# A change to a kernel

A Trainium2 kernel in Tile for eight cores. Each change is traced through the code before it is run; then its result is given, and at the end why.

## The inputs

From the reference program:

~~~python
kernel_name = 'mk_decoder_preln_d1_seqx_r2_b698ed'
~~~

The reference program's inputs, by name, type and shape, before any split over the cores:

~~~text
x: bfloat16 [8, 224, 512]
ctx_1024: bfloat16 [8, 750, 512]
L0_attn_Wq: bfloat16 [512, 512]
L0_attn_Wk: bfloat16 [512, 512]
L0_attn_Wv: bfloat16 [512, 512]
L0_attn_Wo: bfloat16 [512, 512]
L0_attn_G1: bfloat16 [512, 32]
L0_attn_G2: bfloat16 [32, 512]
L0_attn_gamma: bfloat16 [512]
L0_attn_beta: bfloat16 [512]
L0_attn_theta: bfloat16 [16, 1, 32]
L0_xattn_w_q: bfloat16 [512, 512]
L0_xattn_w_kv: bfloat16 [512, 1024]
L0_xattn_w_proj: bfloat16 [512, 512]
L0_xattn_w_rel: bfloat16 [1, 16]
L0_ffn_w_gate: bfloat16 [2048, 512]
L0_ffn_w_up: bfloat16 [2048, 512]
L0_ffn_w_down: bfloat16 [512, 2048]
~~~

## The kernel

This version passes the check below.

~~~python
import contextlib
import math
import numpy as np
import ml_dtypes
from concourse import mybir
from concourse.libnrt import PhysicalAddress, get_dma_mask_from_physical, logical_to_physical_core_id
ALL = ("core_a", "core_b", "hbm")
GROUP = [list(range(8))]
BF = mybir.dt.bfloat16
F16 = mybir.dt.float16
F32 = mybir.dt.float32
I32 = mybir.dt.int32
AF = mybir.ActivationFunctionType
OP = mybir.AluOpType
AX = mybir.AxisListType
MAGIC = 12582912.0
NT = 112
SUM_LO, SUM_HI = 1e-20, 1e20
BIAS_SPAN = 80.0
def to_first(arm, rank):
    first = arm.logical - arm.logical % 8
    src = logical_to_physical_core_id(first + rank, arm.node_id_4)
    dst = logical_to_physical_core_id(first, arm.node_id_4)
    return PhysicalAddress.from_phys(dst, node_id=arm.node_id_4), get_dma_mask_from_physical(src, dst)
def input_shard_spec():
    return {
        "x": (ALL, None, None),
        "ctx_1024": (ALL, None, None),
        "L0_ffn_w_gate": (ALL, None),
        "L0_ffn_w_up": (ALL, None),
        "L0_ffn_w_down": (None, ALL),
    }
def kernel(tc, ins, outs):
    build(tc, ins, outs, BIAS_SPAN)
def build(tc, ins, outs, bias_span):
    nc = tc.nc
    out = outs[0]
    A = {k[3:]: v for k, v in ins.items() if k.startswith("L0_")}
    bf16 = ml_dtypes.bfloat16
    jj = np.arange(750)
    aux_np = np.zeros((128, 768), np.float32)
    for r in range(4):
        aux_np[32 * r + 0, 0:750] = (jj // 256) * 256
        aux_np[32 * r + 1, 0:750] = jj % 256
        aux_np[32 * r + 2] = -1.0
    jx = np.zeros((128, 7), np.float32)
    jx[:, 0:6] = np.arange(768).reshape(6, 128).T
    jx[110:, 6] = -30000.0
    ident_t = nc.inline_tensor(np.eye(128).astype(bf16), name="ident_c")
    ident16_t = nc.inline_tensor(np.eye(128).astype(np.float16), name="identh_c")
    mm_, nn_ = np.arange(NT)[:, None], np.arange(NT)[None, :]
    mask_t = nc.inline_tensor(np.concatenate([np.ones((NT, NT)), mm_ <= nn_], 1).astype(bf16), name="mask_c")
    aux_t = nc.inline_tensor(aux_np.astype(bf16), name="aux_c")
    jidx_t = nc.inline_tensor(np.ascontiguousarray(jx, dtype=np.float32), name="jidx_c")
    st = contextlib.ExitStack()
    with st:
        P = st.enter_context(tc.sbuf_pool(name="keep", bufs=1))
        PA = st.enter_context(tc.psum_pool(name="psa", bufs=2))
        PB = st.enter_context(tc.psum_pool(name="psb", bufs=4))
        fst = contextlib.ExitStack()
        F = fst.enter_context(tc.sbuf_pool(name="fast", bufs=1))
        def psA(name):
            return PA.tile([128, 2, 512], F32, name=name, tag="A")
        def psB(name, shape=(128, 512), dt=F32):
            return PB.tile(list(shape), dt, name=name, tag="B")
        zer = F.tile([128, 512], BF, name="zer")
        nc.vector.memset(zer[:], 0.0)
        dum = F.tile([128, 1], F32, name="dum")
        nc.scalar.activation(dum[:], zer[:, 0:1], AF.Silu)
        mhalf = P.tile([128, 1], F32, name="mhalf")
        nc.gpsimd.memset(mhalf[:], -0.5)
        pos = F.tile([128, 224], F32, name="pos")
        nc.gpsimd.iota(pos[:], [[1, 224]], base=0, channel_multiplier=0, allow_small_or_imprecise_dtypes=True)
        x1nT = F.tile([128, 4, 2, 128], BF, name="x1nT")
        nc.vector.memset(x1nT[:, :, :, NT:128], 0.0)
        onesf = F.tile([128, 128], F32, name="onesf")
        nc.gpsimd.memset(onesf[:], 1.0)
        n1536 = P.tile([128, 1], F32, name="n1536")
        nc.gpsimd.memset(n1536[:], -1536.0)
        def dm(n, nm):
            ps = psA(f"dm{nm}")
            for i in range(n):
                nc.tensor.matmul(ps[:, i % 2, :], zer[:, 0:128], zer[:], start=True, stop=True)
        def warm(n, nm):
            for i in range(n):
                ps = psB(f"warm{nm}{i}")
                nc.tensor.matmul(ps[:], zer[:, 0:128], zer[:], start=True, stop=True)
        xs = [F.tile([NT, 512], BF, name=f"x{t}") for t in range(2)]
        for t in range(2):
            (nc.sync if t == 0 else nc.scalar).dma_start(out=xs[t][:], in_=ins["x"][0, t * NT:(t + 1) * NT, :])
        thb = F.tile([128, 4], BF, name="thb")
        nc.scalar.dma_start(out=thb[:], in_=A["attn_theta"][:, :, :].rearrange("h o d -> (h o d)").rearrange("(t p) -> p t", p=128))
        ident = P.tile([128, 128], BF, name="ident")
        nc.sync.dma_start(out=ident[:], in_=ident_t[:, :])
        def loadw(pool, name, ap, eng, **kw):
            w = pool.tile([128, ap.shape[0] // 128, ap.shape[1]], BF, name=name, **kw)
            eng.dma_start(out=w[:], in_=ap.rearrange("(k p) f -> p k f", p=128))
            return w
        wk = F.tile([128, 2, 4, 256], BF, name="wk", tag="w4", bufs=4)
        wq = F.tile([128, 2, 4, 256], BF, name="wq", tag="w4", bufs=4)
        for hf in range(2):
            for w, nm in ((wk, "attn_Wk"), (wq, "attn_Wq")):
                nc.sync.dma_start(out=w[:, hf, :, :], in_=A[nm][:, 256 * hf:256 * hf + 256].rearrange("(k p) f -> p k f", p=128))
        wv = loadw(F, "wv", A["attn_Wv"][:, :], nc.sync, tag="w4", bufs=4)
        mask = F.tile([NT, 2 * NT], BF, name="mask")
        nc.scalar.dma_start(out=mask[:], in_=mask_t[:, :])
        wrel = P.tile([128, 16], BF, name="wrel")
        nc.scalar.dma_start(out=wrel[:], in_=A["xattn_w_rel"][0, :].partition_broadcast(128))
        jidx = F.tile([128, 7], F32, name="jidx")
        nc.scalar.dma_start(out=jidx[:], in_=jidx_t[:, :])
        g1 = F.tile([128, 4, 128], BF, name="g1")
        nc.vector.memset(g1[:, :, 32:128], 0.0)
        nc.sync.dma_start(out=g1[:, :, 0:32], in_=A["attn_G1"][:, :].rearrange("(k p) f -> p k f", p=128))
        g2 = F.tile([128, 512], BF, name="g2")
        nc.vector.memset(g2[:], 0.0)
        nc.sync.dma_start(out=g2[0:32, :], in_=A["attn_G2"][:, :])
        ctxs = F.tile([128, 6, 512], BF, name="ctxs", tag="c6", bufs=2)
        nc.vector.memset(ctxs[96:128, 5, :], 0.0)
        nc.sync.dma_start(out=ctxs[:, 0:5, :], in_=ins["ctx_1024"][0, 0:640, :].rearrange("(k p) f -> p k f", p=128))
        nc.sync.dma_start(out=ctxs[0:110, 5, :], in_=ins["ctx_1024"][0, 640:750, :])
        wo = loadw(F, "wo", A["attn_Wo"][:, :], nc.sync, tag="w4", bufs=4)
        wkv = loadw(F, "wkv", A["xattn_w_kv"][:, :], nc.sync, tag="G8", bufs=2)
        gam = F.tile([NT, 512], BF, name="gam")
        bet = F.tile([NT, 512], BF, name="bet")
        nc.sync.dma_start(out=gam[:], in_=A["attn_gamma"][:].partition_broadcast(NT))
        nc.sync.dma_start(out=bet[:], in_=A["attn_beta"][:].partition_broadcast(NT))
        fw = [F.tile([128, 2, 512], BF, name="fwg", tag="fw", bufs=3), F.tile([128, 2, 512], BF, name="fwu", tag="fw", bufs=3), F.tile([128, 4, 256], BF, name="fwd", tag="fw", bufs=3)]
        for w, k in zip(fw, ("ffn_w_gate", "ffn_w_up", "ffn_w_down")):
            nc.sync.dma_start(out=w[:], in_=A[k][:, :].rearrange("(k p) f -> p k f", p=128))
        wxq = loadw(F, "wxq", A["xattn_w_q"][:, :], nc.sync, tag="w4", bufs=4)
        ident16 = P.tile([128, 128], F16, name="ident16")
        nc.sync.dma_start(out=ident16[:], in_=ident16_t[:, :])
        wxp = loadw(F, "wxp", A["xattn_w_proj"][:, :], nc.sync, tag="w4", bufs=4)
        def stats(pool, src, eps, nm):
            bs = pool.tile([NT, 6], F32, name="bs" + nm, tag="bs", bufs=2)
            nc.vector.bn_stats(bs[:], src)
            mv = pool.tile([NT, 2], F32, name="mv" + nm, tag="mv", bufs=2)
            nc.vector.bn_aggr(mv[:], bs[:])
            ve = pool.tile([NT, 1], F32, name="ve" + nm, tag="ve", bufs=2)
            nc.vector.tensor_scalar(out=ve[:], in0=mv[:, 1:2], scalar1=eps, scalar2=None, op0=OP.add)
            rs = pool.tile([NT, 1], F32, name="rs" + nm, tag="rs", bufs=2)
            nc.gpsimd.tensor_tensor(out=rs[:], in0=ve[:], in1=mhalf[0:NT, :], op=OP.pow)
            return mv, rs
        def normed(pool, src, eps, nm, dt=BF):
            mv, rs = stats(pool, src, eps, nm)
            xn = pool.tile([NT, 512], dt, name="xn" + nm, tag="s2" if dt == F32 else "xnb", bufs=4 if dt == F32 else 2)
            nc.vector.tensor_scalar(out=xn[:], in0=src, scalar1=mv[:, 0:1], scalar2=rs[:, 0:1], op0=OP.subtract, op1=OP.mult)
            return xn
        def padT(pool, name, **kw):
            xT = pool.tile([128, 4, 128], BF, name=name, **kw)
            if pool is not F:
                nc.gpsimd.memset(xT[:, :, NT:128], 0.0)
            return xT
        def transp(xT, xn, nm, idt=None, dt=BF, bias=None, act=False):
            pt = psB("pt" + nm, (128, 4, 128), dt)
            for k in range(4):
                nc.tensor.transpose(pt[:, k, 0:NT], xn[:, k * 128:(k + 1) * 128], (idt or ident)[0:NT, 0:NT])
            if bias is None:
                nc.vector.tensor_copy(xT, pt[:, :, 0:NT])
            elif act:
                nc.scalar.activation(xT, pt[:, :, 0:NT], AF.Identity, bias=n1536[:, 0:1])
            else:
                nc.vector.tensor_scalar(out=xT, in0=pt[:, :, 0:NT], scalar1=bias, scalar2=None, op0=OP.add)
        th = F.tile([128, 4], F32, name="th")
        turns = F.tile([128, 4, 224], F32, name="turns", tag="big4", bufs=3)
        frac = F.tile([128, 4, 224], F32, name="frac", tag="big4", bufs=3)
        half = F.tile([128, 4, 224], F32, name="half", tag="big4", bufs=3)
        sn = F.tile([128, 4, 224], BF, name="sn", tag="tr2", bufs=2)
        cs = F.tile([128, 4, 224], BF, name="cs", tag="tr2", bufs=2)
        with tc.manual_schedule(engines={mybir.EngineType.PE, mybir.EngineType.DVE, mybir.EngineType.Pool}):
            warm(9, "a")
            def turn(g):
                nc.gpsimd.tensor_scalar(out=turns[:, g, :], in0=pos[:], scalar1=th[:, g:g + 1], scalar2=1.0 / (2 * math.pi), op0=OP.mult, op1=OP.mult)
            def fracs(gp):
                gs = slice(2 * gp, 2 * gp + 2)
                nc.vector.tensor_scalar(out=frac[:, gs, :], in0=turns[:, gs, :], scalar1=MAGIC, scalar2=-MAGIC, op0=OP.add, op1=OP.add)
                nc.vector.tensor_tensor(out=frac[:, gs, :], in0=turns[:, gs, :], in1=frac[:, gs, :], op=OP.subtract)
            lnx = [stats(F, xs[t][:], 1e-5, f"a{t}") for t in range(2)]
            nc.gpsimd.tensor_copy(th[:], thb[:])
            for g in range(4):
                turn(g)
            xna = []
            for t in range(2):
                mv, rs = lnx[t]
                xn = F.tile([NT, 512], BF, name=f"xna{t}", tag="xnb", bufs=2)
                nc.vector.tensor_scalar(out=xn[:], in0=xs[t][:], scalar1=mv[:, 0:1], scalar2=rs[:, 0:1], op0=OP.subtract, op1=OP.mult)
                xna.append(xn)
            for t in range(2):
                transp(x1nT[:, :, t, 0:NT], xna[t], f"a{t}")
            warm(2, "c")
            fracs(0)
            fracs(1)
        def trig(gp):
            gs = slice(2 * gp, 2 * gp + 2)
            nc.scalar.activation(half[:, gs, :], frac[:, gs, :], AF.Sin, scale=math.pi)
            nc.scalar.activation(sn[:, gs, :], frac[:, gs, :], AF.Sin, scale=2 * math.pi * (1 - 1e-6))
            nc.vector.scalar_tensor_tensor(out=half[:, gs, :], in0=half[:, gs, :], scalar=-2.0, in1=half[:, gs, :], op0=OP.mult, op1=OP.mult)
            nc.vector.tensor_scalar(out=cs[:, gs, :], in0=half[:, gs, :], scalar1=1.0, scalar2=None, op0=OP.add)
        lr = {}
        def proj_kq(gp):
            for nm, w in (("k", wk), ("q", wq)):
                ps = psB(f"ps{nm}{gp}")
                for g2_ in range(2):
                    g = 2 * gp + g2_
                    for k in range(4):
                        nc.tensor.matmul(ps[:, g2_ * 224:g2_ * 224 + 224], w[:, gp, k, g2_ * 128:(g2_ + 1) * 128], x1nT[:, k, :, 0:NT], start=(k == 0), stop=(k == 3))
                s = F.tile([128, 2, 224], BF, name=f"{nm}raw{gp}", tag="raw", bufs=4)
                nc.scalar.activation(s[:].rearrange("p a n -> p (a n)"), ps[:, 0:448], AF.Silu)
                raws[nm, gp] = s
                yield
        raws = {}
        def lrpe(gp):
            for nm in "kq":
                for tn, tb in (("c", cs), ("s", sn)):
                    d = F.tile([128, 2, 224], BF, name=f"{nm}{tn}{gp}")
                    nc.vector.tensor_tensor(out=d[:], in0=raws[nm, gp][:], in1=tb[:, 2 * gp:2 * gp + 2, :], op=OP.mult)
                    lr[nm + tn, gp] = d
        vs = F.tile([NT, 2, 512], BF, name="vs")
        def proj_v():
            for t in range(2):
                vps = psB(f"vps{t}")
                for k in range(4):
                    nc.tensor.matmul(vps[:], x1nT[:, k, t, :], wv[:, k, :], start=(k == 0), stop=(k == 3))
                nc.scalar.copy(vs[:, t, :], vps[0:NT, :])
                yield
        th_g = F.tile([NT, 2, 512], F32, name="th_g", tag="big4", bufs=3)
        def gate():
            g1ps = psB("g1ps")
            for k in range(4):
                nc.tensor.matmul(g1ps[:, 0:256], g1[:, k, :], x1nT[:, k, :, :], start=(k == 0), stop=(k == 3))
            g1T = F.tile([128, 256], BF, name="g1T")
            nc.scalar.copy(g1T[:], g1ps[:, 0:256])
            yield
            for t in range(2):
                gps = psB(f"gps{t}")
                nc.tensor.matmul(gps[:], g1T[:, t * 128:(t + 1) * 128], g2[:], start=True, stop=True)
                nc.scalar.activation(th_g[:, t, :], gps[0:NT, :], AF.Tanh, scale=0.5)
                yield
        x1 = [P.tile([NT, 512], F32, name=f"x1_{t}") for t in range(2)]
        xb = x1
        QZ = [[F.tile([128, 2, 4, NT], BF, name=f"QZ{t}{hf}") for hf in range(2)] for t in range(2)]
        oTs = [padT(F, f"oT{t}") for t in range(2)]
        mode, warmth = [True], [False]
        def self_attn(t):
            oT = oTs[t]
            nq = slice(t * NT, (t + 1) * NT)
            mb = mask[:, NT - t * NT:].unsqueeze(1).to_broadcast([NT, 2, (t + 1) * NT])
            ets = {}
            for g in range(4):
                for pr in range(2):
                    ep = psA(f"ep{t}{g}{pr}")
                    for mt in range(t + 1):
                        for ci, cc_ in enumerate("cs"):
                            for i in range(2):
                                r = 2 * pr + i
                                rows = slice(32 * r, 32 * r + 32)
                                nc.tensor.matmul(ep[0:NT, i, mt * NT:(mt + 1) * NT], lr["k" + cc_, g // 2][rows, g % 2, mt * NT:(mt + 1) * NT], lr["q" + cc_, g // 2][rows, g % 2, nq], start=(ci == 0), stop=(ci == 1))
                    et = F.tile([NT, 2, (t + 1) * NT], BF, name=f"et{t}{g}{pr}", tag="et", bufs=8)
                    if t and mode[0]:
                        nc.scalar.copy(et[:, :, 0:NT], ep[0:NT, :, 0:NT])
                        nc.vector.tensor_tensor(out=et[:, :, NT:2 * NT], in0=ep[0:NT, :, NT:2 * NT], in1=mb[:, :, NT:2 * NT], op=OP.mult)
                    else:
                        nc.vector.tensor_tensor(out=et[:], in0=ep[0:NT, :, 0:(t + 1) * NT], in1=mb, op=OP.mult)
                    ets[g, pr] = et
                    yield
            ops = psB(f"ops{t}", (128, 4, NT))
            for g in range(4):
                for mt in range(t + 1):
                    for r in range(4):
                        h = 4 * g + r
                        nc.tensor.matmul(ops[32 * r:32 * r + 32, g, :], vs[:, mt, h * 32:h * 32 + 32], ets[g, r // 2][:, r % 2, mt * NT:(mt + 1) * NT], start=(mt == 0), stop=(mt == t), skip_group_check=True)
            if t:
                nc.scalar.copy(oT[:, :, 0:NT], ops[:])
            else:
                nc.vector.tensor_copy(oT[:, :, 0:NT], ops[:])
            yield
        x2nT = [padT(F, f"x2nT{t}") for t in range(2)]
        def wo_ln(t):
            wps = psB(f"wps{t}")
            for g in range(4):
                nc.tensor.matmul(wps[:], oTs[t][:, g, :], wo[:, g, :], start=(g == 0), stop=(g == 3))
            y2 = F.tile([NT, 512], F32, name=f"y2{t}", tag="s2", bufs=4)
            nc.vector.scalar_tensor_tensor(out=y2[:], in0=th_g[:, t, :], scalar=1.0, in1=wps[0:NT, :], op0=OP.add, op1=OP.mult)
            mv, rs = stats(F, y2[:], 4e-5, f"b{t}")
            yield
            nc.vector.scalar_tensor_tensor(out=y2[:], in0=y2[:], scalar=mv[:, 0:1], in1=gam[:], op0=OP.subtract, op1=OP.mult)
            nc.vector.scalar_tensor_tensor(out=x1[t][:], in0=y2[:], scalar=rs[:, 0:1], in1=xb[t][:], op0=OP.mult, op1=OP.add)
            mv, rs = stats(F, x1[t][:], 1e-5, f"c{t}")
            yield
            xn = F.tile([NT, 512], BF, name=f"xnc{t}", tag="xnb", bufs=2)
            nc.vector.tensor_scalar(out=xn[:], in0=x1[t][:], scalar1=mv[:, 0:1], scalar2=rs[:, 0:1], op0=OP.subtract, op1=OP.mult)
            yield
            transp(x2nT[t][:, :, 0:NT], xn, f"c{t}")
            yield
        def q_proj(t):
            for hf in range(2):
                qp = psB(f"qp{t}{hf}")
                for g2_ in range(2):
                    g = 2 * hf + g2_
                    for k in range(4):
                        nc.tensor.matmul(qp[:, g2_ * NT:(g2_ + 1) * NT], wxq[:, k, g * 128:(g + 1) * 128], x2nT[t][:, k, 0:NT], start=(k == 0), stop=(k == 3))
                for r_ in range(4):
                    rows = slice(32 * r_, 32 * r_ + 32)
                    src = qp[rows, 0:2 * NT].rearrange("p (g n) -> p g n", g=2)
                    if hf == 0:
                        nc.scalar.activation(QZ[t][hf][rows, :, r_, :], src, AF.Copy, scale=1.0 / math.sqrt(32.0))
                    else:
                        nc.vector.tensor_scalar(out=QZ[t][hf][rows, :, r_, :], in0=src, scalar1=1.0 / math.sqrt(32.0), scalar2=None, op0=OP.mult)
        Eb = F.tile([128, 6, 16], F32, name="Eb")
        Ebb = F.tile([128, 6, 16], BF, name="Ebb")
        VE = F.tile([128, 6, 16, 34], BF, name="VE")
        def key_bias():
            wneg = F.tile([128, 16], F32, name="wneg")
            nc.gpsimd.tensor_scalar(out=wneg[:], in0=wrel[:], scalar1=-1.0, scalar2=None, op0=OP.mult)
            wtop = F.tile([128, 16], F32, name="wtop")
            nc.gpsimd.tensor_scalar(out=wtop[:], in0=wneg[:], scalar1=0.0, scalar2=749.0, op0=OP.max, op1=OP.mult)
            barg = F.tile([128, 6, 16], F32, name="barg")
            nc.gpsimd.tensor_tensor(out=barg[:], in0=wneg[:].unsqueeze(1).to_broadcast([128, 6, 16]), in1=jidx[:, 0:6].unsqueeze(2).to_broadcast([128, 6, 16]), op=OP.mult)
            nc.gpsimd.tensor_tensor(out=barg[:], in0=barg[:], in1=wtop[:].unsqueeze(1).to_broadcast([128, 6, 16]), op=OP.subtract)
            nc.gpsimd.tensor_scalar(out=barg[:, 5, :], in0=barg[:, 5, :], scalar1=jidx[:, 6:7], scalar2=None, op0=OP.add)
            span_check()
            yield
            nc.scalar.activation(Eb[:], barg[:], AF.Exp)
            nc.gpsimd.tensor_copy(Ebb[:], Eb[:])
            nc.gpsimd.tensor_copy(VE[:, :, :, 32:33], Ebb[:].unsqueeze(3))
            yield
        ctxT = F.tile([128, 4, 6, 128], BF, name="ctxT", tag="c6", bufs=2)
        def ctx_t():
            for kt in range(6):
                pt = psB(f"ctp{kt}", (128, 4, 128), BF)
                for k in range(4):
                    nc.tensor.transpose(pt[:, k, :], ctxs[:, kt, k * 128:(k + 1) * 128], ident[:])
                nc.scalar.copy(ctxT[:, :, kt, :], pt[:])
                yield
        KT = [F.tile([128, 768], BF, name=f"KT{g}") for g in range(4)]
        def k_proj(g, eng):
            for hf in range(2):
                cols = slice(384 * hf, 384 * hf + 384)
                ps = psB(f"kps{g}{hf}")
                for k in range(4):
                    nc.tensor.matmul(ps[:, 0:384], wkv[:, k, g * 128:(g + 1) * 128], ctxT[:, k, 3 * hf:3 * hf + 3, :], start=(k == 0), stop=(k == 3))
                if eng:
                    nc.vector.tensor_copy(KT[g][:, cols], ps[:, 0:384])
                else:
                    nc.scalar.copy(KT[g][:, cols], ps[:, 0:384])
                yield
        def v_proj():
            for kt in range(6):
                ps = psB(f"vcp{kt}")
                for k in range(4):
                    nc.tensor.matmul(ps[:], ctxT[:, k, kt, :], wkv[:, k, 512:1024], start=(k == 0), stop=(k == 3))
                src = ps[:].rearrange("p (h d) -> p h d", h=16)
                if kt < 3:
                    vr = F.tile([128, 512], BF, name=f"vr{kt}", tag="vr", bufs=2)
                    nc.scalar.copy(vr[:], ps[:])
                    nc.gpsimd.tensor_tensor(out=VE[:, kt, :, 0:32], in0=vr[:].rearrange("p (h d) -> p h d", h=16), in1=Ebb[:, kt, :].unsqueeze(2).to_broadcast([128, 16, 32]), op=OP.mult)
                else:
                    nc.vector.tensor_tensor(out=VE[:, kt, :, 0:32], in0=src, in1=Eb[:, kt, :].unsqueeze(2).to_broadcast([128, 16, 32]), op=OP.mult)
                yield
        wmean = P.tile([128, 3], F32, name="wmean")
        thr = F.tile([128, 3], F32, name="thr")
        nthr = F.tile([128, 3], F32, name="nthr")
        def ffn_mean():
            part = F.tile([128, 3], F32, name="part")
            for i in range(3):
                junk = F.tile([128, 1024], BF, name=f"junk{i}", tag="s2", bufs=4)
                nc.scalar.activation(junk[:], fw[i][:].rearrange("p a b -> p (a b)"), AF.Abs, accum_out=part[:, i:i + 1])
                yield
            tot = psB("tot")
            nc.tensor.matmul(tot[:, 0:3], onesf[:], part[:], start=True, stop=True)
            mine = F.tile([128, 3], F32, name="mine")
            nc.vector.tensor_copy(mine[:], tot[:, 0:3])
            every = F.tile([128, 8, 3], F32, name="every")
            with tc.collective(replica_groups=GROUP, shared_outs=[every[:]], sems=1) as cc:
                inc = cc.remote_dma_broadcast_einops(every[:], mine[:], remote_sem=cc.sems[0], repeat="R p f -> S p R f")
                cc.wait_inc(cc.sems[0], inc, acquire=[every[:]])
            yield
            nc.vector.tensor_reduce(wmean[:], every[:].rearrange("p r f -> p f r"), axis=AX.X, op=OP.add)
            nc.vector.tensor_scalar(out=wmean[:], in0=wmean[:], scalar1=1.0 / (2048 * 512), scalar2=1e-5, op0=OP.mult, op1=OP.max)
            nc.vector.tensor_scalar(out=thr[:], in0=wmean[:], scalar1=0.5, scalar2=None, op0=OP.mult)
            nc.vector.tensor_scalar(out=nthr[:], in0=wmean[:], scalar1=-0.5, scalar2=None, op0=OP.mult)
        wall = [P.tile([128, 8, 1024], BF, name=f"wall{i}") for i in range(3)]
        wgA = wall[0][:].rearrange("p r (k i) -> p r k i", k=4)
        wuA = wall[1][:].rearrange("p r (k i) -> p r k i", k=4)
        wdA = wall[2][:].rearrange("p r (h o) -> p r h o", h=2)
        wmine, tqs = [], []
        def ffn_tern():
            for i in range(3):
                f = fw[i][:].rearrange("p a b -> p (a b)")
                neg = F.tile([128, 1024], BF, name=f"neg{i}", tag="s2", bufs=4)
                eng = nc.vector
                eng.tensor_scalar(out=neg[:], in0=f, scalar1=nthr[:, i:i + 1], scalar2=None, op0=OP.is_lt)
                tq = F.tile([128, 1024], BF, name=f"tq{i}", tag="tq", bufs=3)
                eng.tensor_scalar(out=tq[:], in0=f, scalar1=thr[:, i:i + 1], scalar2=None, op0=OP.is_gt)
                eng.tensor_tensor(out=tq[:], in0=tq[:], in1=neg[:], op=OP.subtract)
                tqs.append(tq)
                yield
        def ffn_wt():
            for i in range(3):
                tq = tqs[i]
                pt = psB(f"wt{i}", (128, 1024), BF)
                for b in range(8):
                    if i < 2:
                        tt, kt = b // 4, b % 4
                        o = pt[:, kt * 256 + tt * 128:kt * 256 + tt * 128 + 128]
                        src = tq[:, tt * 512 + kt * 128:tt * 512 + kt * 128 + 128]
                    else:
                        tt, hf = b // 2, b % 2
                        o = pt[:, hf * 512 + tt * 128:hf * 512 + tt * 128 + 128]
                        src = tq[:, tt * 256 + hf * 128:tt * 256 + hf * 128 + 128]
                    nc.tensor.transpose(o, src, ident[:])
                wm = F.tile([128, 1024], BF, name=f"wm{i}", tag="fw", bufs=3)
                if i == 2:
                    nc.vector.tensor_copy(wm[:], pt[:])
                else:
                    nc.scalar.copy(wm[:], pt[:])
                wmine.append(wm)
                yield
        def ffn_bcast(i):
            with tc.collective(replica_groups=GROUP, shared_outs=[wall[i][:]], sems=1) as cc:
                inc = cc.remote_dma_broadcast_einops(wall[i][:], wmine[i][:], remote_sem=cc.sems[0], repeat="R p f -> S p R f")
                cc.wait_inc(cc.sems[0], inc, acquire=[wall[i][:]])
        rcall = F.tile([NT, 4, 8], F32, name="rcall")
        okm = F.tile([128, 1], F32, name="okm")
        nc.gpsimd.memset(okm[:], 0.0)
        okn = F.tile([128, 1], F32, name="okn")
        okall = F.tile([128, 8, 1], F32, name="okall")
        oksum = F.tile([128, 1], F32, name="oksum")
        okint = P.tile([128, 1], I32, name="okint")
        bad = []
        def span_check():
            wab = F.tile([128, 1], F32, name="wab")
            nc.vector.tensor_reduce(wab[:], wrel[:], axis=AX.X, op=OP.max, apply_absolute_value=True)
            nc.vector.tensor_scalar(out=spanok[:], in0=wab[:], scalar1=749.0, scalar2=bias_span, op0=OP.mult, op1=OP.is_le)
        spanok = F.tile([128, 1], F32, name="spanok")
        last, last_st, NSEND = [], contextlib.ExitStack(), 4
        def sum_check():
            cc = last_st.enter_context(tc.collective(replica_groups=GROUP, shared_outs=[okall[:], gath[0][:], gath[1][:]], sems=NSEND + 1))
            last.append(cc)
            a = F.tile([NT, 32], F32, name="ok_a")
            rf = rcall[:].rearrange("p a b -> p (a b)")
            nc.vector.tensor_scalar(out=a[:], in0=rf, scalar1=1.0 / SUM_HI, scalar2=None, op0=OP.is_ge)
            nc.vector.scalar_tensor_tensor(out=a[:], in0=rf, scalar=1.0 / SUM_LO, in1=a[:], op0=OP.is_le, op1=OP.mult)
            nc.vector.tensor_reduce(okm[0:NT, :], a[:], axis=AX.X, op=OP.min)
            nc.vector.tensor_tensor(out=okm[0:NT, :], in0=okm[0:NT, :], in1=spanok[0:NT, :], op=OP.mult)
            yield
            ps = psA("okps")
            nc.tensor.matmul(ps[:, 0, 0:1], onesf[:], okm[:], start=True, stop=True)
            nc.vector.tensor_copy(okn[:], ps[:, 0, 0:1])
            inc = cc.remote_dma_broadcast_einops(okall[:], okn[:], remote_sem=cc.sems[0], repeat="R p f -> S p R f")
            cc.wait_inc(cc.sems[0], inc, acquire=[okall[:]])
            yield
        def flag():
            nc.vector.tensor_reduce(oksum[:], okall[:].rearrange("p r f -> p f r"), axis=AX.X, op=OP.add)
            nc.vector.tensor_scalar(out=okint[:], in0=oksum[:], scalar1=-1.0, scalar2=8.0 * NT, op0=OP.mult, op1=OP.add)
        def load_flag():
            bad.append(nc.values_load(okint[0:1, 0:1], min_val=0, max_val=8 * NT, skip_runtime_bounds_check_because="a count of rows"))
        NP = 4
        pTs = [F.tile([128, 2, 4, 128], BF, name=f"pT{b}") for b in range(NP)]
        xoTs = oTs
        units = [(g, kp) for g in range(4) for kp in range(3)]
        def cross_fast(t):
            xoT = xoTs[t]
            avs = {}
            def logits(u):
                g, kp = units[u]
                ps = psA(f"xp{t}{g}{kp}")
                for j in range(2):
                    kt = 2 * kp + j
                    nc.tensor.matmul(ps[:, j, 0:4 * NT], KT[g][:, kt * 128:(kt + 1) * 128], QZ[t][g // 2][:, g % 2, :, :], start=True, stop=True)
                pT = pTs[u % NP]
                nc.scalar.activation(pT[:, :, :, 0:NT], ps[:, :, 0:4 * NT].rearrange("p j (r n) -> p j r n", r=4), AF.Exp)
            def av(u):
                g, kp = units[u]
                hf = g // 2
                pT = pTs[u % NP]
                if u % 6 == 0:
                    avs[hf] = psB(f"av{t}{hf}")
                a = avs[hf]
                for j in range(2):
                    kt = 2 * kp + j
                    for r in range(4):
                        h = 4 * g + r
                        h8 = h % 8
                        nc.tensor.matmul(a[:, h8 * 33:h8 * 33 + 33], pT[:, j, r, :], VE[:, kt, h, 0:33], start=(u % 6 == 0 and j == 0 and r == 0), stop=(kt == 5), skip_group_check=True)
                if u % 6 == 5:
                    a3 = a[0:NT, 0:264].rearrange("p (h d) -> p h d", h=8)
                    rc = rcall[:, 2 * t + hf, :].unsqueeze(2)
                    nc.vector.reciprocal(rc, a3[:, :, 32:33])
                    xo = F.tile([NT, 8, 32], BF, name=f"xo{t}{hf}", tag="xo", bufs=2)
                    nc.vector.tensor_tensor(out=xo[:], in0=a3[:, :, 0:32], in1=rc.to_broadcast([NT, 8, 32]), op=OP.mult)
                    avs[hf] = xo
            def xot(hf):
                xo = avs[hf][:].rearrange("p h d -> p (h d)")
                pt = psB(f"xot{t}{hf}", (128, 2, 128), BF)
                for k in range(2):
                    nc.tensor.transpose(pt[:, k, 0:NT], xo[:, k * 128:(k + 1) * 128], ident[0:NT, 0:NT])
                nc.vector.tensor_copy(xoT[:, 2 * hf:2 * hf + 2, 0:NT], pt[:, :, 0:NT])
            for u in range(12):
                logits(u)
                if u >= 2:
                    av(u - 2)
                if u == 9:
                    xot(0)
                yield
            av(10)
            av(11)
            yield
            xot(1)
            yield
        def ffn_in(pool, t, x2, xoT, wxp, nm, res):
            pp = psB(f"pp{nm}")
            for g in range(4):
                nc.tensor.matmul(pp[:], xoT[:, g, :], wxp[:, g, :], start=(g == 0), stop=(g == 3))
            nc.vector.tensor_tensor(out=x2[:], in0=x1[t][:], in1=pp[0:NT, :], op=OP.add)
            mv, rs = stats(pool, x2[:], 1e-5, f"d{nm}")
            yield
            xn = pool.tile([NT, 512], F32, name=f"xnd{nm}", tag="s2", bufs=4)
            nc.vector.tensor_scalar(out=xn[:], in0=x2[:], scalar1=mv[:, 0:1], scalar2=rs[:, 0:1], op0=OP.subtract, op1=OP.mult)
            am = pool.tile([NT, 1], F32, name=f"am{nm}", tag="am", bufs=2)
            nc.vector.tensor_reduce(am[:], xn[:], axis=AX.X, op=OP.max, apply_absolute_value=True)
            sx = pool.tile([NT, 1], F32, name=f"sx{nm}", tag="sx", bufs=2)
            nc.vector.tensor_scalar(out=sx[:], in0=am[:], scalar1=1e-5, scalar2=1.0 / 127.0, op0=OP.max, op1=OP.mult)
            isx = pool.tile([NT, 1], F32, name=f"isx{nm}", tag="isx", bufs=2)
            nc.vector.reciprocal(isx[:], sx[:])
            xq = pool.tile([NT, 512], F16, name=f"xq{nm}", tag="xq", bufs=1)
            nc.vector.tensor_scalar(out=xq[:], in0=xn[:], scalar1=isx[:, 0:1], scalar2=1536.0, op0=OP.mult, op1=OP.add)
            yield
            xqT = xqTs[t] if pool is F else padT(pool, f"xqT{nm}", tag="xqT", bufs=2)
            transp(xqT[:, :, 0:NT], xq, f"e{nm}", ident16, F16, -1536.0, act=silu[0])
            ss = pool.tile([NT, 4], F32, name=f"ss{nm}", tag="ss", bufs=2)
            nc.vector.tensor_scalar(out=ss[:, 0:2], in0=wmean[0:NT, 0:2], scalar1=sx[:, 0:1], scalar2=None, op0=OP.mult)
            nc.vector.tensor_scalar(out=ss[:, 2:3], in0=ss[:, 0:1], scalar1=0.5, scalar2=None, op0=OP.mult)
            nc.vector.tensor_tensor(out=ss[:, 3:4], in0=ss[:, 2:3], in1=ss[:, 1:2], op=OP.mult)
            res.extend([xqT, ss])
            yield
        silu = [False]
        def ffn_body(pool, t, x2, xqT, ss, yo, nm):
            h = pool.tile([NT, 4, 512], BF, name=f"h{nm}", tag="big4", bufs=3)
            hm = pool.tile([NT, 4], F32, name=f"hm{nm}", tag="hm", bufs=2)
            def absmax(c):
                nc.vector.tensor_reduce(hm[:, c:c + 1], h[:, c, :], axis=AX.X, op=OP.max, apply_absolute_value=True)
            for c in range(4):
                gp = psB(f"gp{nm}{c}")
                up = psB(f"up{nm}{c}")
                for ps, wA in ((gp, wgA), (up, wuA)):
                    for k in range(4):
                        nc.tensor.matmul(ps[:].rearrange("p (r i) -> p r i", r=2), xqT[:, k, :], wA[:, 2 * c:2 * c + 2, k, :], start=(k == 0), stop=(k == 3))
                    if ps is up:
                        break
                    sg = pool.tile([NT, 512], F32, name=f"sg{nm}{c}", tag="s2", bufs=4)
                    if silu[0]:
                        nc.scalar.activation(sg[:], gp[0:NT, :], AF.Silu, scale=ss[:, 0:1])
                    else:
                        nc.scalar.activation(sg[:], gp[0:NT, :], AF.Tanh, scale=ss[:, 2:3])
                        nc.vector.scalar_tensor_tensor(out=sg[:], in0=sg[:], scalar=1.0, in1=gp[0:NT, :], op0=OP.add, op1=OP.mult)
                    mult = ss[:, 1:2] if silu[0] else ss[:, 3:4]
                    if c:
                        absmax(c - 1)
                    yield
                nc.vector.scalar_tensor_tensor(out=h[:, c, :], in0=up[0:NT, :], scalar=mult, in1=sg[:], op0=OP.mult, op1=OP.mult)
                yield
            absmax(3)
            yield "gu"
            ha = pool.tile([NT, 1], F32, name=f"ha{nm}", tag="ha", bufs=2)
            nc.vector.tensor_reduce(ha[:], hm[:, 0:4], axis=AX.X, op=OP.max)
            sh = pool.tile([NT, 1], F32, name=f"sh{nm}", tag="sh", bufs=2)
            nc.vector.tensor_scalar(out=sh[:], in0=ha[:], scalar1=1e-5, scalar2=1.0 / 127.0, op0=OP.max, op1=OP.mult)
            ish = pool.tile([NT, 1], F32, name=f"ish{nm}", tag="ish", bufs=2)
            nc.vector.reciprocal(ish[:], sh[:])
            hq = pool.tile([NT, 4, 512], F16, name=f"hq{nm}", tag="big4", bufs=3)
            if pool is F:
                hqT = hqTs[t]
            else:
                hqT = pool.tile([128, 16, 128], BF, name=f"hqT{nm}", tag="hqT", bufs=2)
                nc.gpsimd.memset(hqT[:, :, NT:128], 0.0)
            hqf = hq[:].rearrange("p a b -> p (a b)")
            for b in range(2):
                nc.vector.tensor_scalar(out=hq[:, 2 * b:2 * b + 2, :], in0=h[:, 2 * b:2 * b + 2, :], scalar1=ish[:, 0:1], scalar2=1536.0, op0=OP.mult, op1=OP.add)
            sd = pool.tile([NT, 1], F32, name=f"sd{nm}", tag="sd", bufs=2)
            nc.vector.tensor_tensor(out=sd[:], in0=sh[:], in1=wmean[0:NT, 2:3], op=OP.mult)
            yield
            for b in range(2):
                pt = psB(f"hp{nm}{b}", (128, 8, 128), F16)
                for k in range(8):
                    kk = 8 * b + k
                    nc.tensor.transpose(pt[:, k, 0:NT], hqf[:, kk * 128:kk * 128 + 128], ident16[0:NT, 0:NT])
                if b == 0:
                    nc.scalar.activation(hqT[:, 8 * b:8 * b + 8, 0:NT], pt[:, :, 0:NT], AF.Identity, bias=n1536[:, 0:1])
                else:
                    nc.vector.tensor_scalar(out=hqT[:, 8 * b:8 * b + 8, 0:NT], in0=pt[:, :, 0:NT], scalar1=-1536.0, scalar2=None, op0=OP.add)
                yield
            for hh in range(2):
                cols = slice(256 * hh, 256 * hh + 256)
                yp = psB(f"yp{nm}{hh}")
                for kk in range(16):
                    nc.tensor.matmul(yp[:, 0:256], hqT[:, kk, :], wdA[:, kk // 2, kk % 2, cols], start=(kk == 0), stop=(kk == 15))
                    if kk % 8 == 7:
                        yield
                nc.vector.scalar_tensor_tensor(out=yo[:, cols], in0=yp[0:NT, 0:256], scalar=sd[:, 0:1], in1=x2[:, cols], op0=OP.mult, op1=OP.add)
                yield
        xqTs = x2nT
        hqTs, x2 = [], []
        gath = [F.tile([NT, 8, 512], BF, name=f"gath{t}", tag="G8", bufs=2) for t in range(2)]
        def send(t, cols, sem):
            cc = last[0]
            dst = gath[t][:, :, cols]
            for arm in tc.SwitchCoreId([mybir.EngineType.Pool]):
                rank = arm.logical % 8
                pa, mask = to_first(arm, rank)
                cc.remote_dma(gath[t][:, rank, cols], yo[t][:, cols], remote_sem=cc.sems[sem], pid=pa.pnc, routing_id=pa.rid, dma_engine_mask=mask)
                if rank == 0:
                    cc.wait_inc(cc.sems[sem], sum(to_first(arm, k)[1].bit_count() for k in range(8)), acquire=[dst])
            nc.sync.dma_start(out=out[:, t * NT:(t + 1) * NT, cols].rearrange("r p f -> p r f"), in_=dst)
        def gather(t, yo, gath=gath):
            with tc.collective(replica_groups=GROUP, shared_outs=[gath[t][:]], sems=1) as cc:
                inc = cc.remote_dma_broadcast_einops(gath[t][:], yo[:], remote_sem=cc.sems[0], repeat="R p f -> S p R f")
                cc.wait_inc(cc.sems[0], inc, acquire=[gath[t][:]])
            nc.sync.dma_start(out=out[:, t * NT:(t + 1) * NT, :].rearrange("r p f -> p r f"), in_=gath[t][:])
        yo = [F.tile([NT, 512], BF, name=f"yo{t}") for t in range(2)]
        def run(g, n=1000):
            for _ in range(n):
                if next(g, "end") == "end":
                    return False
            return True
        def until_gu(g):
            while next(g, "gu") != "gu":
                pass
        def chain(*gs):
            for g in gs:
                yield from g
        def merge(main, fill, every=1, n=1):
            c = 0
            while next(main, "end") != "end":
                c += 1
                if c % every == 0:
                    run(fill, n)
        def merge_n(main, fill, n):
            for _ in range(n):
                run(main, 1)
                run(fill, 1)
        def true_max(W):
            aux = W.tile([128, 768], BF, name="aux")
            nc.sync.dma_start(out=aux[:], in_=aux_t[:, :])
            cx = W.tile([128, 6, 512], BF, name="cx")
            nc.gpsimd.memset(cx[96:128, 5, :], 0.0)
            nc.sync.dma_start(out=cx[:, 0:5, :], in_=ins["ctx_1024"][0, 0:640, :].rearrange("(k p) f -> p k f", p=128))
            nc.sync.dma_start(out=cx[0:110, 5, :], in_=ins["ctx_1024"][0, 640:750, :])
            wkv = loadw(W, "wkv_t", A["xattn_w_kv"][:, :], nc.sync)
            wxq = loadw(W, "wxq_t", A["xattn_w_q"][:, :], nc.sync)
            wxp = loadw(W, "wxp_t", A["xattn_w_proj"][:, :], nc.sync)
            ones = W.tile([128, 32], BF, name="ones_t")
            nc.gpsimd.memset(ones[:], 1.0)
            MT = W.tile([NT, 2, 4, 4, 32], BF, name="MT")
            nc.gpsimd.memset(MT[:], 0.0)
            wr4 = wrel[0:NT, :].rearrange("p (g r) -> p g r", g=4)
            for t in range(2):
                for c in range(2):
                    nc.vector.tensor_scalar(out=MT[:, t, :, :, c], in0=wr4, scalar1=-1.0, scalar2=None, op0=OP.mult)
            cxT = W.tile([128, 4, 6, 128], BF, name="cxT")
            for kt in range(6):
                pt = psB(f"sct{kt}", (128, 4, 128), BF)
                for k in range(4):
                    nc.tensor.transpose(pt[:, k, :], cx[:, kt, k * 128:(k + 1) * 128], ident[:])
                nc.vector.tensor_copy(cxT[:, :, kt, :], pt[:])
            KT = W.tile([128, 4, 768], BF, name="KT_t")
            for g in range(4):
                for hf in range(2):
                    ps = psB(f"sk{g}{hf}")
                    for k in range(4):
                        nc.tensor.matmul(ps[:, 0:384], wkv[:, k, g * 128:(g + 1) * 128], cxT[:, k, 3 * hf:3 * hf + 3, :], start=(k == 0), stop=(k == 3))
                    nc.scalar.copy(KT[:, g, 384 * hf:384 * hf + 384], ps[:, 0:384])
            VC = W.tile([128, 6, 512], BF, name="VC")
            for kt in range(6):
                ps = psB(f"sv{kt}")
                for k in range(4):
                    nc.tensor.matmul(ps[:], cxT[:, k, kt, :], wkv[:, k, 512:1024], start=(k == 0), stop=(k == 3))
                nc.scalar.copy(VC[:, kt, :], ps[:])
            sgath = [W.tile([NT, 8, 512], BF, name=f"sgath{t}") for t in range(2)]
            xT = padT(W, "sxT", tag="sxT", bufs=2)
            for t in range(2):
                x2T = padT(W, f"sx2T{t}", tag="sx2T", bufs=2)
                transp(x2T[:, :, 0:NT], normed(W, x1[t][:], 1e-5, f"s{t}"), f"s{t}")
                qp = psB(f"sq{t}")
                for g in range(4):
                    for k in range(4):
                        nc.tensor.matmul(qp[:, g * NT:(g + 1) * NT], wxq[:, k, g * 128:(g + 1) * 128], x2T[:, k, 0:NT], start=(k == 0), stop=(k == 3))
                Q = W.tile([128, 4, NT], BF, name=f"sQ{t}", tag="sQ", bufs=2)
                nc.vector.tensor_scalar(out=Q[:].rearrange("p g n -> p (g n)"), in0=qp[:, 0:4 * NT], scalar1=1.0 / math.sqrt(32.0), scalar2=None, op0=OP.mult)
                aq = W.tile([128, 4, NT], BF, name=f"aq{t}", tag="aq", bufs=2)
                def aux_rows(g, nm):
                    pt = psB(nm, (128, 128), BF)
                    nc.tensor.transpose(pt[:, 0:NT], MT[:, t, g, :, :].rearrange("p r c -> p (r c)"), ident[0:NT, 0:NT])
                    nc.vector.tensor_copy(aq[:, g, :], pt[:, 0:NT])
                xT = padT(W, f"sxoT{t}", tag="sxT", bufs=2)
                for g in range(4):
                    aux_rows(g, f"sa{t}{g}")
                    mx = W.tile([NT, 2, 4], F32, name=f"mx{t}{g}", tag="mx", bufs=2)
                    for pr in range(2):
                        for hf in range(2):
                            ps = psA(f"sm{t}{g}{pr}{hf}")
                            cols = slice(375 * hf, 375 * hf + 375)
                            for i in range(2):
                                r0 = 32 * (2 * pr + i)
                                nc.tensor.matmul(ps[0:NT, i, 0:375], Q[r0:r0 + 32, g, :], KT[r0:r0 + 32, g, cols], start=True, stop=False)
                                nc.tensor.matmul(ps[0:NT, i, 0:375], aq[r0:r0 + 2, g, :], aux[r0:r0 + 2, cols], start=False, stop=True)
                            nc.vector.tensor_reduce(mx[:, hf, 2 * pr:2 * pr + 2], ps[0:NT, :, 0:375], axis=AX.X, op=OP.max)
                    nc.vector.tensor_tensor(out=MT[:, t, g, :, 2], in0=mx[:, 0, :], in1=mx[:, 1, :], op=OP.max)
                    aux_rows(g, f"sb{t}{g}")
                    av = psB(f"sav{t}{g}")
                    for kt in range(6):
                        n = 128 if kt < 5 else 110
                        for pr in range(2):
                            ps = psA(f"sl{t}{g}{pr}{kt}")
                            ks = slice(kt * 128, kt * 128 + n)
                            for i in range(2):
                                r0 = 32 * (2 * pr + i)
                                nc.tensor.matmul(ps[0:n, i, 0:NT], KT[r0:r0 + 32, g, ks], Q[r0:r0 + 32, g, :], start=True, stop=False)
                                nc.tensor.matmul(ps[0:n, i, 0:NT], aux[r0:r0 + 3, ks], aq[r0:r0 + 3, g, :], start=False, stop=True)
                            pT = W.tile([128, 2, NT], BF, name=f"spT{t}{g}{pr}{kt}", tag="spT", bufs=3)
                            nc.scalar.activation(pT[0:n, :, :], ps[0:n, :, 0:NT], AF.Exp)
                            for i in range(2):
                                r = 2 * pr + i
                                h = 4 * g + r
                                rows = slice(32 * r, 32 * r + 32)
                                nc.tensor.matmul(av[rows, 0:NT], VC[0:n, kt, 32 * h:32 * h + 32], pT[0:n, i, :], start=(kt == 0), stop=(kt == 5), skip_group_check=True)
                                nc.tensor.matmul(av[rows, NT:2 * NT], ones[0:n, :], pT[0:n, i, :], start=False, stop=(kt == 5), skip_group_check=True)
                    rc = W.tile([128, NT], F32, name=f"src{t}{g}", tag="src", bufs=2)
                    nc.vector.reciprocal(rc[:], av[:, NT:2 * NT])
                    nc.vector.tensor_tensor(out=xT[:, g, 0:NT], in0=av[:, 0:NT], in1=rc[:], op=OP.mult)
                sx2 = W.tile([NT, 512], F32, name=f"sx2_{t}", tag="sx2", bufs=2)
                res = []
                run(ffn_in(W, t, sx2, xT, wxp, f"s{t}", res))
                syo = W.tile([NT, 512], BF, name=f"syo{t}", tag="syo", bufs=2)
                silu[0] = True
                run(ffn_body(W, t, sx2, res[0], res[1], syo, f"s{t}"))
                gather(t, syo, sgath)
        E_ = mybir.EngineType
        with tc.manual_schedule(engines={E_.PE, E_.Activation, E_.Pool, E_.DVE}):
            trig(0)
            for t in range(2):
                nc.gpsimd.memset(oTs[t][:, :, NT:128], 0.0)
                nc.gpsimd.memset(x2nT[t][:, :, NT:128], 0.0)
            for hf in range(2):
                nc.gpsimd.memset(QZ[0][hf][:], 0.0)
            for b in range(NP):
                nc.gpsimd.memset(pTs[b][:, :, :, NT:128], 0.0)
            pv, kq0, kq1 = proj_v(), proj_kq(0), proj_kq(1)
            ga, fm, kb = gate(), ffn_mean(), key_bias()
            sa0, sa1 = self_attn(0), self_attn(1)
            ct, vp = ctx_t(), v_proj()
            w0, w1 = wo_ln(0), wo_ln(1)
            def hqT_slot(t):
                hqT_ = F.tile([128, 16, 128], BF, name=f"hqT{t}", tag="c6", bufs=2)
                nc.gpsimd.memset(hqT_[:, :, NT:128], 0.0)
                hqTs.append(hqT_)
            def late():
                hqT_slot(0)
                x2.extend(F.tile([NT, 512], F32, name=f"x2_{t}", tag="tr2", bufs=2) for t in range(2))
            tern, wt = ffn_tern(), ffn_wt()
            kp = [k_proj(0, 0), k_proj(1, 0), k_proj(2, 1), k_proj(3, 0)]
            run(kq0)
            lrpe(0)
            run(kq1, 1)
            trig(1)
            run(kq1)
            run(pv, 1)
            run(sa0, 2)
            lrpe(1)
            run(pv)
            run(ga, 1)
            run(kb, 1)
            run(kb)
            run(sa0, 2)
            run(ga)
            run(sa0, 2)
            run(ct, 1)
            run(sa0, 2)
            run(ct, 1)
            run(sa0)
            for t in range(2):
                nc.gpsimd.tensor_tensor(out=xb[t][:], in0=xs[t][:], in1=bet[:], op=OP.add)
            run(ct, 2)
            run(w0, 1)
            run(ct)
            run(kp[0], 1)
            run(w0, 1)
            run(kp[0])
            run(fm, 1)
            run(w0, 1)
            run(vp, 2)
            run(fm, 1)
            run(vp, 1)
            run(w0)
            run(fm, 1)
            run(vp, 1)
            q_proj(0)
            run(vp)
            for hf in range(2):
                nc.gpsimd.memset(QZ[1][hf][:], 0.0)
            late()
            run(fm, 1)
            mode[0] = False
            c0, c1 = cross_fast(0), cross_fast(1)
            kf = chain(*kp[1:])
            for u in range(4):
                run(c0, 1)
                run(sa1, 1)
                run(kf, 1)
                run(sa1, 1)
                if u == 3:
                    run(fm)
            run(c0, 1)
            run(sa1)
            run(tern, 1)
            run(kf, 1)
            run(w1, 1)
            run(c0, 1)
            run(wt, 1)
            ffn_bcast(0)
            run(w1, 1)
            run(kf)
            run(c0, 1)
            run(c0, 2)
            run(w1, 1)
            run(c0, 1)
            run(w1)
            run(tern, 1)
            run(c0, 1)
            q_proj(1)
            run(c0, 1)
            run(wt, 1)
            ffn_bcast(1)
            hqT_slot(1)
            run(c0, 1)
            r0, r1 = [], []
            run(c1, 1)
            run(c0, 1)
            run(c1, 1)
            run(c0)
            i0 = ffn_in(F, 0, x2[0], xoTs[0], wxp, "0", r0)
            run(i0, 1)
            for t in range(2):
                nc.gpsimd.memset(gath[t][:], 0.0)
            run(c1, 2)
            run(i0, 1)
            run(tern, 1)
            run(c1, 3)
            run(i0)
            run(c1, 1)
            run(wt, 1)
            ffn_bcast(2)
            b0 = ffn_body(F, 0, x2[0], r0[0], r0[1], yo[0], "0")
            run(b0, 1)
            run(c1, 1)
            run(b0, 1)
            run(c1, 1)
            run(c1, 3)
            silu[0] = True
            run(b0, 1)
            run(c1)
            run(b0, 1)
            i1 = ffn_in(F, 1, x2[1], xoTs[1], wxp, "1", r1)
            run(i1, 1)
            run(b0, 1)
            run(i1, 1)
            run(b0, 3)
            run(i1)
            until_gu(b0)
            b1 = ffn_body(F, 1, x2[1], r1[0], r1[1], yo[1], "1")
            sc = sum_check()
            run(b1, 2)
            run(b0, 1)
            run(b1, 2)
            run(b0, 2)
            run(b1, 1)
            run(sc, 1)
            run(b1, 2)
            run(sc)
            until_gu(b1)
            lo, hi = slice(0, 256), slice(256, 512)
            run(b1, 1)
            run(b0, 3)
            send(0, lo, 1)
            run(b0, 1)
            run(b1, 2)
            run(b0)
            send(0, hi, 2)
            flag()
            run(b1, 3)
            send(1, lo, 3)
            run(b1, 2)
            load_flag()
            run(b1)
            send(1, hi, 4)
            last_st.close()
        fst.close()
        with tc.If(bad[0] != 0):
            with tc.sbuf_pool(name="slow", bufs=1) as W:
                true_max(W)
~~~

## The check

Each version is built for the chip and then run in the instruction-level simulator with its race detector on. The run must end, and the outputs must be finite and agree with the reference within bounds. A version can fail by a data race, a semaphore race, a deadlock, NaN or inf, wrong values, a read of memory that it has not written, or a refusal by the build. The simulator fills memory that was never written with NaN and refuses most reads of bytes that still belong to an earlier tile. Tile gives a tile its slot at its first write; tiles of one tag take their slots in the order in which the code first writes them, while other ready work may be reordered; a deadlock over slots is found when the kernel is built. The race detector takes semaphore waits and drains, with what follows from them, as order. Queue order serves between TensorE's matmuls and transposes, except in the row-tile case below; on another engine it does not order a compute instruction's write after an earlier compute instruction's read, whatever the distance. It also counts as data races, when nothing orders them, two engines on one PSUM bank and 32-partition quadrant, reads included; two matmuls from different row tiles of one tiling mode into one bank and quadrant; and two Pool instructions in which different Q7 cores both read or both write the same 16 partitions, the cores being counted from each operand's start partition. A wait on an engine's compute instruction covers its earlier compute instructions. Most reads of SBUF or PSUM bytes last written under another tensor's name are refused, padding included.

## Change 1, to the kernel above

~~~diff
--- before.py
+++ after.py
@@ -238,7 +238,7 @@
                 yield
         x1 = [P.tile([NT, 512], F32, name=f"x1_{t}") for t in range(2)]
         xb = x1
-        QZ = [[F.tile([128, 2, 4, NT], BF, name=f"QZ{t}{hf}") for hf in range(2)] for t in range(2)]
+        QZ = [[F.tile([128, 2, NT], BF, name=f"QZ{t}{hf}") for hf in range(2)] for t in range(2)]
         oTs = [padT(F, f"oT{t}") for t in range(2)]
         mode, warmth = [True], [False]
         def self_attn(t):
@@ -299,13 +299,11 @@
                     g = 2 * hf + g2_
                     for k in range(4):
                         nc.tensor.matmul(qp[:, g2_ * NT:(g2_ + 1) * NT], wxq[:, k, g * 128:(g + 1) * 128], x2nT[t][:, k, 0:NT], start=(k == 0), stop=(k == 3))
-                for r_ in range(4):
-                    rows = slice(32 * r_, 32 * r_ + 32)
-                    src = qp[rows, 0:2 * NT].rearrange("p (g n) -> p g n", g=2)
-                    if hf == 0:
-                        nc.scalar.activation(QZ[t][hf][rows, :, r_, :], src, AF.Copy, scale=1.0 / math.sqrt(32.0))
-                    else:
-                        nc.vector.tensor_scalar(out=QZ[t][hf][rows, :, r_, :], in0=src, scalar1=1.0 / math.sqrt(32.0), scalar2=None, op0=OP.mult)
+                src = qp[:, 0:2 * NT].rearrange("p (g n) -> p g n", g=2)
+                if hf == 0:
+                    nc.scalar.activation(QZ[t][hf][:], src, AF.Copy, scale=1.0 / math.sqrt(32.0))
+                else:
+                    nc.vector.tensor_scalar(out=QZ[t][hf][:], in0=src, scalar1=1.0 / math.sqrt(32.0), scalar2=None, op0=OP.mult)
         Eb = F.tile([128, 6, 16], F32, name="Eb")
         Ebb = F.tile([128, 6, 16], BF, name="Ebb")
         VE = F.tile([128, 6, 16, 34], BF, name="VE")
@@ -467,7 +465,9 @@
                 ps = psA(f"xp{t}{g}{kp}")
                 for j in range(2):
                     kt = 2 * kp + j
-                    nc.tensor.matmul(ps[:, j, 0:4 * NT], KT[g][:, kt * 128:(kt + 1) * 128], QZ[t][g // 2][:, g % 2, :, :], start=True, stop=True)
+                    for r in range(4):
+                        rows = slice(32 * r, 32 * r + 32)
+                        nc.tensor.matmul(ps[:, j, r * NT:(r + 1) * NT], KT[g][rows, kt * 128:(kt + 1) * 128], QZ[t][g // 2][rows, g % 2, :], start=(r == 0), stop=True, skip_group_check=True)
                 pT = pTs[u % NP]
                 nc.scalar.activation(pT[:, :, :, 0:NT], ps[:, :, 0:4 * NT].rearrange("p j (r n) -> p j r n", r=4), AF.Exp)
             def av(u):
@@ -741,8 +741,6 @@
             for t in range(2):
                 nc.gpsimd.memset(oTs[t][:, :, NT:128], 0.0)
                 nc.gpsimd.memset(x2nT[t][:, :, NT:128], 0.0)
-            for hf in range(2):
-                nc.gpsimd.memset(QZ[0][hf][:], 0.0)
             for b in range(NP):
                 nc.gpsimd.memset(pTs[b][:, :, :, NT:128], 0.0)
             pv, kq0, kq1 = proj_v(), proj_kq(0), proj_kq(1)
@@ -796,8 +794,6 @@
             run(vp, 1)
             q_proj(0)
             run(vp)
-            for hf in range(2):
-                nc.gpsimd.memset(QZ[1][hf][:], 0.0)
             late()
             run(fm, 1)
             mode[0] = False
~~~

### Trace

1. The hunks in order.
 - Allocation of `QZ`: four bf16 tiles in pool `fast` go from `[128, 2, 4, NT]` to `[128, 2, NT]`, each under its own name and tag.
 - `q_proj`: four evacuations per `hf`, of 32 partitions each, become one of 128 partitions, from the tag-B tile `qp` into `QZ[t][hf][:]`.
 - `logits` in `cross_fast`: one matmul with K=128 and 448 columns per `j` becomes four with K=32 and 112 columns, into bank `j` of the tag-A tile `ps`.
 - The Pool memsets of `QZ[0]` are removed.
 - The Pool memsets of `QZ[1]` are removed.
 No semaphore or collective is named in any hunk.

2. Allocation. Bytes per partition for one `QZ` fall from 2*4*112*2 = 1792 to 2*112*2 = 448. The four tiles give back 4*1344 = 5376 bytes. Growth is negative, so space closes.

3. The evacuation in `q_proj`. `src = qp[:, 0:2 * NT].rearrange("p (g n) -> p g n", g=2)` has shape [128, 2, 112], which equals the new `QZ[t][hf][:]`. The matmuls before it write `qp[:, g2_ * NT:(g2_ + 1) * NT]`: columns 0..111 for `g2_`=0 and 112..223 for `g2_`=1. They use 128 stationary columns, so all 128 partitions of those columns are written. ScalarE reads fp32 PSUM and writes bf16 SBUF for `hf`=0. VectorE does so for `hf`=1, with one tensor input. Both are legal. `qp` is a separate tag-B tile for each `hf`, so the two engines read different banks. This hunk is sound.

4. The removed memsets. Is there any byte of `QZ` that is now read but not written? Before, the diagonal blocks were written and the other blocks relied on zeros. Now the tile has no off-diagonal blocks. For `t`=0, `hf`=0 the activation covers partitions 0..127, both `g` entries and 112 columns each, which is the whole tile. `hf`=1 and `t`=1 are alike. The readers take `QZ[t][g // 2][rows, g % 2, :]`, inside that region. `q_proj(0)` precedes the first `run(c0, 1)`, and `q_proj(1)` precedes the first `run(c1, 1)`. The Pool-to-writer dependency left with the memsets. No unwritten read arises.

5. Arithmetic of `logits`. Head `4*g + r` has its key features on partitions 32r..32r+31 of `KT[g]`, and its query features on the same partitions of `QZ`. The old zero blocks made the contraction over 128 rows equal to the one over those 32. The new slice computes this directly. For `r`=0 the output is columns 0..111, for `r`=1 it is 112..223, for `r`=2 224..335 and for `r`=3 336..447. The reader's `rearrange("p j (r n) -> p j r n", r=4)` expects exactly that layout. Shapes: lhsT [32, 128], rhs [32, 112], output [128, 112]. Both operands start at 32r, a legal row tile position, and 448 fp32 columns fit in a 512-column bank. The build has no printed reason to refuse the operands.

6. Accumulation flags. `start=(r == 0)` clears the bits of the whole bank over all four quadrants at the first matmul. Those for `r`=1..3 do not clear, and their columns have clear bits, so they overwrite, provided they land in issue order. `j`=0 and `j`=1 are separate 2 KiB banks of the [128, 2, 512] fp32 tile, and each has its own `r`=0 start. The flags alone give the intended values.

7. Which row tile writes which bank? Take `t`=0, `u`=0: `g`=0, `kp`=0.
 - `j`=0, `r`=0: rows 0..31, row tile 0, bank 0 of `ps`, partitions 0..127.
 - `j`=0, `r`=1: rows 32..63, row tile 32, bank 0, partitions 0..127.
 - `j`=0, `r`=2: rows 64..95, row tile 64, same bank.
 - `j`=0, `r`=3: rows 96..127, row tile 96, same bank.
 - `j`=1: the same four into bank 1.
 Middle unit `u`=6: `g`=2, `kp`=0 uses `KT[2]` and `QZ[0][1]` with the same pattern. The last, `u`=11: `g`=3, `kp`=2, `kt`=4 and 5, does too. There are 24 such groups per `t`. The question is whether anything orders the four writes in a bank.

8. The four matmuls stand next to each other on the TensorE queue. Their columns are disjoint, so no data dependency links them, and no other engine's instruction lies between them. The Trainium skill's PSUM page says that different row tiles may not access one PSUM bank at the same time and that software must ensure the synchronization. It also reports that two TensorE writes from different row tiles of one tiling mode into one bank and quadrant raise the collision error. Disjoint columns do not help, since the hazard goes by bank and quadrant. All four have the same K=32, M=128 tile shape, hence one tiling mode, and each covers all four quadrants.

9. Does the framework add an order? Tile serializes two different engines on one bank, but leaves two TensorE instructions to queue order, which does not suffice across row tiles. The check states the same exception. `skip_group_check=True` concerns the accumulation groups and supplies no wait. `manual_schedule` covers PE here and fixes queue order only. Nothing closes the suspicion between `r`=0 and `r`=1 of the very first unit.

10. Do other K=32 matmuls in the file have this pattern? In `self_attn`, `ep[0:NT, i, ...]` with `r = 2 * pr + i` gives `pr`=0: row tile 0 to bank 0 and row tile 32 to bank 1. For `pr`=1, tiles 64 and 96 go to the two banks of another psA tile. One bank thus sees a single row tile, and its `c` and `s` terms share that tile. `true_max` separates `i` by bank too. In `ops` the 32-wide slices are output partitions, that is column tiles with K=112. The new `logits` is the one place where a bank receives several row tiles.

11. Reuse of the `ps` slot. The next psA allocation in that slot waits for the ScalarE `Exp` that reads `ps`, and that Exp waits for the last matmul of the group. This orders one unit against another, not the four matmuls within one bank.

12. Weighing. Space, coverage of `QZ`, shapes, layout and flags all close. The finding is certain on every schedule: neighbouring matmuls of row tiles 0, 32, 64 and 96 write one bank and all its quadrants with no wait between them. No build refusal, deadlock or unwritten read was found that would come earlier, and the values would likely be right under in-order execution. The forecast is a data race of the PSUM bank kind at the first `logits(0)` of `cross_fast(0)`.

Verdict before the run: it fails with a data race (chance of passing: 4 in 100).

### Result

The version failed with a data race.

~~~text
concourse.bass_interp.WorkerRaceCondition: Worker process crashed during simulation: 1 (exit code 1), 2 (exit code 1), 3 (exit code 1), 4 (exit code 1), 5 (exit code 1), 6 (exit code 1), 7 (exit code 1), 8 (exit code 1)
Worker 1 raised bass_rust.PsumBankConflict: PSUM bank conflict (core 0): PE WRITE(xp000_643) and the earlier PE WRITE(xp000_643) both use PSUM bank 0, partitions 0-31, and nothing orders them: the earlier instruction is PE instruction #389 and engine PE is only synchronized with PE instructions through #354. PSUM collision: two Tensor Engine matmuls from different row tiles (stationary operands at SBUF partitions 0 and 32, tiling mode 32x128) write the same PSUM bank quadrant (partitions 0-127 and 0-127) without ordering. The PE array runs different row tiles of one tiling mode concurrently; o [cut]
Prior Instruction I-644 :  PE Matmult out=[dt.float32@xp000_643_set:[[1024, 128], [1, 112]]] in=[dt.bfloat16@QZ00_248_set:[[224, 32], [1, 112]], dt.bfloat16@KT0_260_set:[[768, 32], [1, 128]]] start_tensor_calc=True stop_tensor_calc=True tile_size=(32, 128) tile_position=(0, 0) ldweights=False  layer=timed_kernel
Current Instruction I-645 :  PE Matmult out=[dt.float32@xp000_643_set+112:[[1024, 128], [1, 112]]] in=[dt.bfloat16@QZ00_248_set+7168:[[224, 32], [1, 112]], dt.bfloat16@KT0_260_set+24576:[[768, 32], [1, 128]]] start_tensor_calc=False stop_tensor_calc=True tile_size=(32, 128) tile_position=(32, 0) ldweights=False  layer=timed_kernel
Prior Instruction Traceback:
File "kernel.py", line 34, in kernel
build(tc, ins, outs, BIAS_SPAN)
File "kernel.py", line 803, in build
run(c0, 1)
File "kernel.py", line 623, in run
if next(g, "end") == "end":
File "kernel.py", line 500, in cross_fa
~~~

## Trying a fix

Steps 7 and 8 found it. In `xp000_643`, I-644 and I-645 are `r`=0 and `r`=1, tile positions (0, 0) and (32, 0), both in bank 0; PE is synchronized only through #354. A repair must give each row tile its own bank, as `self_attn` does.

~~~diff
--- before.py
+++ after.py
@@ -463,12 +463,14 @@
             def logits(u):
                 g, kp = units[u]
-                ps = psA(f"xp{t}{g}{kp}")
-                for j in range(2):
-                    kt = 2 * kp + j
-                    for r in range(4):
-                        rows = slice(32 * r, 32 * r + 32)
-                        nc.tensor.matmul(ps[:, j, r * NT:(r + 1) * NT], KT[g][rows, kt * 128:(kt + 1) * 128], QZ[t][g // 2][rows, g % 2, :], start=(r == 0), stop=True, skip_group_check=True)
                 pT = pTs[u % NP]
-                nc.scalar.activation(pT[:, :, :, 0:NT], ps[:, :, 0:4 * NT].rearrange("p j (r n) -> p j r n", r=4), AF.Exp)
+                for pr in range(2):
+                    ps = psA(f"xp{t}{g}{kp}{pr}")
+                    for j in range(2):
+                        kt = 2 * kp + j
+                        for i in range(2):
+                            r = 2 * pr + i
+                            rows = slice(32 * r, 32 * r + 32)
+                            nc.tensor.matmul(ps[:, i, j * NT:(j + 1) * NT], KT[g][rows, kt * 128:(kt + 1) * 128], QZ[t][g // 2][rows, g % 2, :], start=True, stop=True)
+                    nc.scalar.activation(pT[:, :, 2 * pr:2 * pr + 2, 0:NT], ps[:, :, 0:2 * NT].rearrange("p i (j n) -> p j i n", j=2), AF.Exp)
             def av(u):
                 g, kp = units[u]
~~~

Bank `i` of each tile now takes only row tile `2 * pr + i`; its two `j` writes share that row tile, so queue order serves. Slot reuse waits for an `Exp` that reads both banks. Each unit takes two tag-A tiles instead of one, but each reader directly follows its matmuls, so no slot cycle is visible. PSUM size is unchanged. The remaining risk is the permuted `Exp` view or a fault hidden so far; both look small. Chance of passing: 88 in 100.

The patched version passed the check.

The run confirms that the row tiles no longer meet unordered in a bank and that the build takes the permuted view; the patched version was not run on a chip. It cures the fault and keeps the compact `QZ`. It gives up the single `Exp` per unit and the second tag-A slot for the next unit. "A repair must give each row tile its own bank" is too strong: a wait between the matmuls would also order them.

## Why change 1 failed

Queue order does not serve between TensorE writes from different row tiles of one tiling mode into one bank and quadrant; the check's text and the Trainium skill's PSUM page give this rule. Before the change one K=128 matmul filled each bank, its zero blocks cancelling the other heads' rows, so a single row position wrote it. A chip would be harmed: that page reports error 1004 at four or more fp32 columns per matmul, and these have 112.

The trace in hindsight. The forecast was right. Step 7 decided it by listing row tiles 0, 32, 64 and 96 on one bank, and steps 8 and 9 established that neither queue order nor the framework separates them. Recounted, 12 units times 2 banks give the 24 groups per `t`, and 4*1344 is 5376 bytes. The first result settles that the build accepts the K=32 operands and that `skip_group_check=True` orders nothing. The pass of the patched version bears out steps 3 and 4 and the K=32 contraction of step 5. The flags of step 6 and the column layout of step 5 were replaced by the patch, so their values were not tested.

To carry over. When matmuls use different row tiles of one tiling mode, as after a full-K matmul is split into row slices, list the PSUM bank and quadrants each one writes; disjoint columns and TensorE queue order do not protect different row tiles in one bank and quadrant. Separate banks or a wait between the writes do.
